# A change to a kernel

A Trainium2 kernel in raw Bass. Each change is traced through the code before it is run; then its result is given, and at the end why.

## The inputs

From the reference program:

~~~python
kernel_name = 'mk_hybrid_d1_jaxref_r8_817ec0'
~~~

The reference program's inputs, by name, type and shape:

~~~text
L0_attn_a_data: float32 [2, 512, 512]
L0_attn_a_mask: int32 [512, 512]
L0_attn_a_weight: float32 [512, 512]
L0_attn_a_bias: float32 [512]
L0_attn_b_in_proj_w: float32 [18560, 512]
L0_attn_b_conv_w: float32 [10240, 1, 4]
L0_attn_b_conv_b: float32 [10240]
L0_attn_b_dt_bias: float32 [128]
L0_attn_b_A_log: float32 [128]
L0_attn_b_D: float32 [128]
L0_attn_b_norm_w: float32 [8192]
L0_attn_b_out_proj_w: float32 [512, 8192]
L0_ffn_gate_w: int32 [512, 1792]
L0_ffn_gate_z: int32 [4, 1792]
L0_ffn_gate_s: float32 [4, 1792]
L0_ffn_up_w: int32 [512, 1792]
L0_ffn_up_z: int32 [4, 1792]
L0_ffn_up_s: float32 [4, 1792]
L0_ffn_down_w: int32 [1792, 512]
L0_ffn_down_z: int32 [14, 512]
L0_ffn_down_s: float32 [14, 512]
~~~

## The kernel

This version passes the check below. Parts that the changes do not touch are left out, as marked.

~~~python
from contextlib import ExitStack
import concourse.bass as bass
from concourse import mybir
# ... lines 4 to 10 stand in the diff
AX_X = mybir.AxisListType.X
B, S, D = 2, 512, 512
T = B * S // P
KT = D // P
LN_EPS = 1e-5
BLK = 32
I = 1792
IT = I // P
PAIRS = IT // 2
GU = 2 * KT * P
H, HD, NS, CS = 128, 64, 128, 128
G = 8
INNER = H * HD
# ... lines 24 to 26 left out
CPB = S // CS
HG = H // G
PAD = TAPS - 1
QG = HG // 2
PAIR = 2 * HD
JP = INNER // PAIR
K = B * JP
OFFC = CPB - 1
HALF = 4
# ... lines 36 to 42 stand in the diff
        def scope():
            inner = ExitStack()
            def sb(name, shape, dt=F32):
                return inner.enter_context(nc.sbuf_tensor(name, shape, dt))
            return inner, sb
        def banks(name):
            inner = ExitStack()
            return inner, [inner.enter_context(nc.psum_tensor(f"{name}{i}", [P, 512], F32)) for i in range(8)]
        banks_ctx, bank = banks("bank")
        ident = ctx.enter_context(nc.sbuf_tensor("ident", [P, P], F32))
        tri = ctx.enter_context(nc.sbuf_tensor("tri", [P, P], F32))
        ones = ctx.enter_context(nc.sbuf_tensor("ones", [P, P], F32))
# ... lines 55 to 90 left out
        def norm_center_act(act, n, t):
# ... lines 92 to 94 left out
            nc.scalar.activation(n.xn[:, t % n.depth], n.x[:, t], ACT.Identity, bias=n.shift[:, t:t + 1],
                                 scale=n.rstd[:, t:t + 1]).then_inc(n.xn_done, 1)
# ... lines 97 to 104 left out
        def norm_high(act, n, t):
            act.wait_ge(n.turned, t + 1)
            nc.scalar.activation(n.lnt[:, 0, :, t * P:(t + 1) * P],
                                 n.banks[t % len(n.banks)][:].rearrange("p (k c) -> p k c", k=KT),
                                 ACT.Copy).then_inc(n.hi_done, 1)
        def norm_low(dve, n, t):
            dve.wait_ge(n.hi_done, t + 1)
            nc.vector.tensor_tensor(n.lnt[:, 1, :, t * P:(t + 1) * P],
                                    n.banks[t % len(n.banks)][:].rearrange("p (k c) -> p k c", k=KT),
                                    n.lnt[:, 0, :, t * P:(t + 1) * P].bitcast(F32),
                                    ALU.subtract).then_inc(n.lo_done, 1)
        x_sb_ctx = ExitStack()
        xr = x_sb_ctx.enter_context(nc.sbuf_tensor("xr", [P, T, D], F32))
        ysq = x_sb_ctx.enter_context(nc.sbuf_tensor("ysq", [P, B * S], F32))
        eps_row = x_sb_ctx.enter_context(nc.sbuf_tensor("eps_row", [P, T], F32))
        x_row = x_sb_ctx.enter_context(nc.sbuf_tensor("x_row", [P, D], F32))
        def sb_x(name, shape, dt=F32):
            return x_sb_ctx.enter_context(nc.sbuf_tensor(name, shape, dt))
# ... lines 123 to 125 left out
        class FfnTiles:
# ... lines 127 to 151 left out
            def load_gu(self, sp, p, j):
                def row(a):
                    return a[bass.ds(2 * p + j, 1)]
                sp.dma_start(self.gu_q[j][:], row(gu_w).rearrange("o p c -> p (o c)")).then_inc(self.gu_loaded[j], 16)
                sp.dma_start(self.gu_zr[j][:], row(gu_z).to_broadcast([P, GU])).then_inc(self.gu_loaded[j], 16)
                sp.dma_start(self.gu_sr[j][:], row(gu_s).to_broadcast([P, GU])).then_inc(self.gu_loaded[j], 16)
            def load_dn(self, sp, p, j):
                def row(a):
                    return a[bass.ds(2 * p + j, 1)]
                sp.dma_start(self.dn_q[:, j], row(dn_w).rearrange("o p c -> p (o c)")).then_inc(self.dn_loaded[j], 16)
                sp.dma_start(self.dn_zr[:, j], row(dn_z).to_broadcast([P, D])).then_inc(self.dn_loaded[j], 16)
                sp.dma_start(self.dn_sr[:, j], row(dn_s).to_broadcast([P, D])).then_inc(self.dn_loaded[j], 16)
        def ffn(name, tiles, dst, lead, following=None):
# ... lines 165 to 173 left out
            g_mm, u_mm, silu_done = sem(name + "_g_mm"), sem(name + "_u_mm"), sem(name + "_silu_done")
# ... lines 175 to 199 left out
            def vector(dve):
# ... lines 201 to 232 left out
                def body(p, last, first=False):
# ... lines 234 to 250 left out
                    def add(t):
# ... lines 252 to 329 left out
            def tensor(pe):
                def body(p, last, first=False):
                    for j in range(2):
                        for half in range(2):
# ... lines 334 to 340 left out
                            for part, dst, done in ((0, g_bank, g_mm), (1, u_bank, u_mm)):
                                if first and u == 0 and part == 1:
                                    lead.tensor_up(pe, n)
                                for i, (k, (a, b)) in enumerate((k, ab) for k in range(KT) for ab in PASSES):
# ... lines 345 to 347 left out
                                    mm = nc.tensor.matmul(dst[half][:], gu[:, j, b, c:c + P],
# ... lines 349 to 352 left out
                    def down(t):
# ... lines 354 to 357 left out
                        for i, (j, (a, b)) in enumerate((j, ab) for j in range(2) for ab in PASSES):
                            mm = nc.tensor.matmul(dn_bank[t % 4][:], h[:, j, a, t * P:(t + 1) * P], dn[:, j, b],
# ... lines 360 to 372 left out
        NR, WR, WOR, OR = 2, 4, 2 * HALF - 1, 2 * HALF
        scope_a, sb = scope()
# ... lines 375 to 383 left out
        early, sb = scope()
# ... lines 385 to 393 left out
        f1 = FfnTiles("f1", xr, bank)
        na.lnt = f1.lnt
        scope_w, sb = scope()
# ... lines 397 to 399 left out
        class Mixing:
# ... lines 401 to 404 left out
            mm, bias_lo, res = sem("a_mm"), sem("a_bias_lo"), sem("a_res")
# ... lines 406 to 437 left out
            def vector(self, dve, n, sub_gu, scale_gu, deq_gu):
                def scale(m, i):
# ... lines 440 to 464 left out
                for k in range(KT):
                    on = block_on[:, k * self.NB:(k + 1) * self.NB]
                    nc.vector.tensor_tensor(wa_raw[:, k].rearrange("p (n c) -> p n c", c=BLK),
                                            wa_raw[:, k].rearrange("p (n c) -> p n c", c=BLK),
                                            on.rearrange("p (m o) -> p m o", o=1).to_broadcast([P, self.NB, BLK]),
                                            ALU.mult).then_inc(self.masked, 1)
# ... lines 471 to 517 left out
            def scalar(self, act, n, high_gu):
# ... lines 519 to 524 left out
                def high_w(k):
                    act.wait_ge(self.masked, k + 1)
                    nc.scalar.activation(wa[:, 0, k], wa_raw[:, k], ACT.Copy).then_inc(self.hi, 1)
                act.wait_ge(consts_zero, 4)
                nc.scalar.activation(share[:], ones[:], ACT.Copy, scale=1.0 / P).then_inc(self.hi, 1)
# ... lines 530 to 541 left out
                nc.scalar.activation(bias_r[:, 0], bias_sb[:], ACT.Copy).then_inc(self.hi, 1)
# ... lines 543 to 562 left out
            def mix(self, pe, t):
# ... lines 564 to 577 left out
                last.then_inc(self.mm, 1)
# ... lines 579 to 607 left out
                pe.wait_ge(self.res, T)
        scope_w.close()
        f1.scope.close()
        acc = xr
# ... lines 612 to 617 stand in the diff
        psum = ExitStack()
        RING = [psum.enter_context(nc.psum_tensor(f"ring{i}", [P, 512], F32)) for i in range(3)]
        ARG = psum.enter_context(nc.psum_tensor("arg", [P, 2, S], F32))
        XT = psum.enter_context(nc.psum_tensor("xt", [P, S], F32))
        ST = psum.enter_context(nc.psum_tensor("st", [P, S], F32))
        YT = psum.enter_context(nc.psum_tensor("yt", [P, S], F32))
        xc = sb("xc", [P, 3, S])
        sz = sb("sz", [P, 3, S])
# ... lines 626 to 633 stand in the diff
        scope_q.close()
        ce = sb("ce", [P, 2, 2, OFFC * CS])
        em = sb("em", [P, 2, S])
        x_dt = sb("x_dt", [P, S])
        x_dec = sb("x_dec", [P, OFFC * PAIR])
        state = sb("state", [P, OFFC, PAIR])
        y = sb("y", [P, 2, S])
        scope_p, sbp = scope()
        pre = sbp("pre", [P, B * S])
# ... lines 643 to 655 stand in the diff
        wo = sb("wo", [P, WOR, 2, D], F32R)
        ygs = sb("ygs", [P, OR, 2, S], F32R)
        scope_s.close()
        early.close()
        nm.banks, nm.lnt, nm.xn = RING + [ARG[:, 0], ARG[:, 1], XT, ST, YT], lnt, m_xn
# ... lines 661 to 681 stand in the diff
        yg_done, yg_hi, yg_lo = sem("yg_done"), sem("yg_hi"), sem("yg_lo")
        out_mm, acc_done = sem("out_mm"), sem("acc_done")
        NG = K // QG
        def need(eng, s, n):
            if n > 0:
                eng.wait_ge(s, n)
        def batch(k):
            return k // JP
        def pair(k):
            return k % JP
# ... lines 692 to 696 left out
        def units_of(k):
            if k < 0:
                return [("b", 0), ("c", 0), ("x", 0), ("z", 0), ("x", 1), ("z", 1), ("x", 2)]
            if k < 2:
                return [("z", 2)] if k == 1 else []
            return ([("x", k + 1), ("z", k + 1)] if k + 1 < K else []) + bc_units(k)
# ... lines 703 to 707 left out
        RINGED = {}
# ... lines 709 to 724 left out
        RING_AT = sorted(RINGED, key=RINGED.get)
# ... lines 726 to 740 left out
        def w_tile(unit):
            kind, i = unit
# ... lines 743 to 745 left out
        def unit_batch(unit):
            kind, i = unit
# ... lines 748 to 750 left out
        class Mixer:
            def load_early(self, sp):
# ... lines 753 to 760 left out
                sp.dma_start(a_neg[:], a_log.to_broadcast([P, H])).then_inc(a_in, 16)
            def vector_sums(self, dve, added):
# ... lines 763 to 765 left out
                def scale(i):
# ... lines 767 to 785 left out
                scale(2)
# ... lines 787 to 789 left out
                scale(3)
            def tensor_sums(self, pe, down):
# ... lines 792 to 794 left out
                norm_turn(pe, nm, 1)
                down(6)
                down(7)
# ... lines 798 to 805 stand in the diff
                        sp.wait_ge(w_lo, u - NR + 1)
# ... lines 807 to 820 stand in the diff
                    sp.dma_start(ce[:, k % 2], e_t[h:h + 2, b * S + CS:(b + 1) * S]
                                 .rearrange("(o h) t -> o h t", o=1).to_broadcast([P, 2, OFFC * CS]))\
                        .then_inc(e_loaded[k % 2], 16)
# ... lines 824 to 844 stand in the diff
                        tiles.load_gu(sp, 0, 0)
                    if 1 <= k < K:
                        load_out(k - 1 if k < K - 1 else K - 1)
                    if k == K - 2:
                        load_out(K - 2)
                    for t in range(CPB):
                        if k == END_AT - 4 + END_STEP * t:
                            sp.wait_ge(f1.stored, 16 * T)
                            need(sp, end_done, t)
                            sp.dma_start(x_row[:], x_mid[t * P:(t + 1) * P, :]).then_inc(x_row_in, 16)
                sp.dma_start(tiles.x_end[:], x_mid.rearrange("(t p) d -> p t d", p=P)[:, CPB:T]).then_inc(e_x, 16)
# ... lines 856 to 859 left out
            def tensor(self, pe, n):
                def ring_free(banked):
                    at = RINGED[banked] - 3
                    if at < 0:
                        return
                    kind, i = RING_AT[at]
                    if kind in ("x", "b", "c"):
                        pe.wait_ge(conv_done, CONVED[kind, i] + 1)
                    elif kind == "z":
# ... lines 869 to 871 left out
                def project(unit):
                    u, b, dst = UNIT[unit], unit_batch(unit), ring_bank(unit)
                    ring_free(unit)
                    pe.wait_ge(w_lo, u + 1)
                    for i, (k, (wp, xp)) in enumerate((k, ab) for k in range(KT) for ab in PASSES):
                        mm = nc.tensor.matmul(dst[:], w_sb[:, u % WR, wp, k * P:(k + 1) * P],
                                              lnt[:, xp, k, b * S:(b + 1) * S],
                                              start=(i == 0), stop=(i == 3 * KT - 1))
                    mm.then_inc(prj_mm, 1)
                def gram(n):
                    pe.wait_ge(silu_bc, n + 1)
                    if n:
# ... lines 884 to 889 stand in the diff
                                              bc[:, n % 2, 1, c * CS:(c + 1) * CS], start=True, stop=True)
                    mm.then_inc(gram_mm, 1)
                def turn_b(n):
                    pe.wait_ge(silu_bc, n + 1)
# ... lines 894 to 922 stand in the diff
                        pe.wait_ge(gt_done, k // QG + 2)
                    for c in range(CPB):
                        mm = nc.tensor.transpose(XT[:, c * CS:(c + 1) * CS], xc[:, k % 3, c * CS:(c + 1) * CS],
                                                 ident[:])
                    mm.then_inc(xt_mm, 1)
                def states(k):
# ... lines 929 to 935 stand in the diff
                    for c in range(OFFC):
                        mm = nc.tensor.matmul(ST[:, c * PAIR:(c + 1) * PAIR],
                                              b_tok[:, k // QG % 2, c * NS:(c + 1) * NS],
                                              x_dec[:, c * PAIR:(c + 1) * PAIR], start=True, stop=True)
                    mm.then_inc(st_mm, 1)
                def outputs(k):
                    pe.wait_ge(em_done, k + 1)
# ... lines 943 to 945 left out
                    need(pe, y_done, k)
                    if k == 0:
                        pe.wait_ge(gt_done, 1)
                    for c in range(CPB):
                        for h in range(2):
                            at = (2 * c + h) * HD
                            mm = nc.tensor.matmul(YT[h * HD:(h + 1) * HD, c * CS:(c + 1) * CS],
# ... lines 953 to 956 left out
                        for h in range(2):
                            mm = nc.tensor.matmul(YT[h * HD:(h + 1) * HD, c * CS:(c + 1) * CS],
# ... lines 959 to 961 left out
                    mm.then_inc(yt_mm, 1)
                def project_out(i, t):
# ... lines 964 to 967 left out
                    for m, (j, (yp, wp)) in enumerate((j, ab) for j in range(HALF * i, HALF * (i + 1))
                                                      for ab in PASSES):
                        mm = nc.tensor.matmul(dst[:], ygs[:, j % OR, yp, t * P:(t + 1) * P], wo[:, j % WOR, wp],
                                              start=(m == 0), stop=(m == 3 * HALF - 1))
                    mm.then_inc(out_mm, 1)
                def square_sums(b):
                    pe.wait_ge(ysq_done, JP * (b + 1))
# ... lines 975 to 977 left out
                    else:
                        pe.wait_ge(em_done, K)
                        dst = ARG[:, 0, 0:CPB]
                    for t in range(CPB):
                        at = b * S + t * P
                        mm = nc.tensor.matmul(dst[:, t:t + 1], ysq[:, at:at + P], ones[:, 0:1], start=True, stop=True)
                    mm.then_inc(ssq_mm, 1)
                def project_dt(b):
                    pe.wait_ge(nm.lo_done, 4 * b + 4)
                    pe.wait_ge(wdt_lo, 1)
                    for i, (k, (wp, xp)) in enumerate((k, ab) for k in range(KT) for ab in PASSES):
                        mm = nc.tensor.matmul(ARG[:, b], wdt[:, wp, k * P:(k + 1) * P], lnt[:, xp, k, b * S:(b + 1) * S],
                                              start=(i == 0), stop=(i == 3 * KT - 1))
                    mm.then_inc(dt_mm, 1)
                def turn_dt():
                    pe.wait_ge(pre_done, 2 * B + 1)
                    for b in range(B):
                        for c in range(CPB):
                            at = b * S + c * CS
                            mm = nc.tensor.transpose((XT, ST)[b][:, c * H:(c + 1) * H], dt_h[:, at:at + CS], ident[:])
                        mm.then_inc(dtt_mm, 1)
                def cumulate():
                    for b in range(B):
                        pe.wait_ge(adt_done, b + 1)
                        for c in range(CPB):
# ... lines 1003 to 1023 stand in the diff
                project(("b", 0))
                project_dt(1)
                project(("c", 0))
                project(("x", 0))
# ... lines 1028 to 1040 stand in the diff
                    if 2 <= k < K - 1:
                        project(("x", k + 1))
# ... lines 1043 to 1050 stand in the diff
                        turn_x(k)
                    for g in gram_in(k):
                        turn_b(g)
                    if 2 <= k < K - 1:
                        project(("z", k + 1))
                    for unit in bc_units(k):
                        project(unit)
# ... lines 1058 to 1066 left out
                    if k == K:
                        pe.wait_ge(em_done, K)
# ... lines 1069 to 1087 left out
            def scalar(self, act, n, high_gu):
                def w_high(unit):
# ... lines 1090 to 1092 left out
                    nc.scalar.activation(w_sb[:, u % WR, 0], w_raw[:, u % NR], ACT.Copy).then_inc(w_hi, 1)
                def tap(unit):
                    kind, i = unit
# ... lines 1096 to 1100 left out
                    else:
                        need(act, ce_done, QG * (i - 1))
                        dst = bc[:, i % 2, "bc".index(kind)]
                    nc.scalar.activation(dst, ring_bank(unit)[:], ACT.Identity, bias=cb[:, tile:tile + 1],
                                         scale=cw[:, tile, PAD:PAD + 1]).then_inc(tap_done, 1)
                def activate_x(k):
                    act.wait_ge(conv_done, CONVED["x", k] + 1)
                    nc.scalar.activation(xc[:, k % 3], xc[:, k % 3], ACT.Silu).then_inc(silu_x, 1)
                def activate_z(k):
                    act.wait_ge(prj_mm, UNIT["z", k] + 1)
                    need(act, yg_lo, k - 2)
                    nc.scalar.activation(sz[:, k % 3], ring_bank(("z", k))[:], ACT.Silu).then_inc(silu_z, 1)
                def activate_bc(n):
                    act.wait_ge(conv_done, CONVED["c", n] + 1)
                    part = bc[:, n % 2].rearrange("p i t -> p (i t)")
                    nc.scalar.activation(part, part, ACT.Silu).then_inc(silu_bc, 1)
                def copy_btok(n):
                    act.wait_ge(btok_mm, n + 1)
                    need(act, st_mm, QG * (n - 1))
# ... lines 1120 to 1128 stand in the diff
                    act.wait_ge(yg_done, k + 1)
                    nc.scalar.activation(y[:, k % 2], y[:, k % 2], ACT.Square).then_inc(y2_done, 1)
                def y_high(k):
                    act.wait_ge(yg_done, k + 1)
                    if k >= OR:
                        act.wait_ge(out_mm, CPB * ((k - OR) // HALF + 1))
                    nc.scalar.activation(ygs[:, k % OR, 0], sz[:, k % 3], ACT.Copy).then_inc(yg_hi, 1)
                def wo_high(j):
# ... lines 1137 to 1139 left out
                    nc.scalar.activation(wo[:, j % WOR, 0], wo_raw[:, j % 2], ACT.Copy).then_inc(wo_hi, 1)
                act.wait_ge(m_w, 96)
                nc.scalar.activation(wdt[:, 0], wdt_raw[:], ACT.Copy).then_inc(wdt_hi, 1)
# ... lines 1143 to 1163 left out
                nc.scalar.activation(a_neg[:], a_neg[:], ACT.Exp).then_inc(softplus, 1)
# ... lines 1165 to 1167 left out
                for b in range(B):
                    act.wait_ge(dt_mm, b + 1)
                    part = slice(b * S, (b + 1) * S)
                    nc.scalar.activation(low[:, part], ARG[:, b], ACT.Abs, bias=dtb_col[:, 0:1]).then_inc(pre_done, 1)
                    nc.scalar.activation(pre[:, part], ARG[:, b], ACT.Relu, bias=dtb_col[:, 0:1]).then_inc(pre_done, 1)
                act.wait_ge(pre_done, 2 * B)
# ... lines 1174 to 1209 stand in the diff
                    nc.scalar.activation(part, part, ACT.Sqrt).then_inc(root_done, 1)
                for k in range(STEPS):
                    if k == SUM_AT + 2:
                        factor_root(0)
# ... lines 1214 to 1216 left out
                    ahead = units_of(k + 1)
# ... lines 1218 to 1263 left out
            def vector(self, dve, n, sub_gu, scale_gu, deq_gu):
                def conv(unit):
                    kind, i = unit
# ... lines 1267 to 1270 left out
                    for j in reversed(range(PAD)):
# ... lines 1272 to 1274 left out
                        nc.vector.scalar_tensor_tensor(out=dst[:, d:S], in0=src[:, 0:S - d],
                                                       scalar=cw[:, tile, j:j + 1], in1=dst[:, d:S],
                                                       op0=ALU.mult, op1=ALU.add)\
                            .then_inc(conv_part if d < PAD else conv_done, 1)
                def mask_gram(n):
                    dve.wait_ge(gram_mm, n + 1)
                    nc.vector.tensor_tensor(
                        gt[:, n % 2].rearrange("p (c l) -> p c l", l=CS),
                        gram_bank(n)[:].rearrange("p (c l) -> p c l", l=CS),
                        tri[:].rearrange("p (o l) -> p o l", o=1).to_broadcast([P, CPB, CS]),
                        ALU.mult).then_inc(gt_done, 1)
                def by_head(a, n):
                    return a.rearrange("p c (h o) -> p (c h) o", o=1).to_broadcast([P, n, HD])
# ... lines 1288 to 1294 stand in the diff
                                            XT[:, 0:OFFC * PAIR].rearrange("p (m q) -> p m q", q=HD),
                                            by_head(dec_q[:, k], 2 * OFFC), ALU.mult)\
                        .then_inc(xdec_done, 1)
                    need(dve, yt_mm, k)
                    nc.vector.tensor_tensor(x_dt[:].rearrange("p (m q) -> p m q", q=HD),
                                            XT[:].rearrange("p (m q) -> p m q", q=HD),
                                            by_head(dt_q[:, k], 2 * CPB), ALU.mult).then_inc(xdt_done, 1)
                def carry(k):
                    dve.wait_ge(st_mm, k + 1)
                    if k == 0:
                        dve.wait_ge(last_done, 1)
                    need(dve, yt_mm, k)
                    nc.vector.tensor_copy(state[:, 0], ST[:, 0:PAIR]).then_inc(st_part, 1)
                    for c in range(1, OFFC):
                        dve.wait_ge(st_part, (2 * OFFC - 2) * k + 2 * c - 1)
                        for h in range(2):
                            at = 2 * pair(k) + h
# ... lines 1312 to 1319 left out
                def decay_c(k):
# ... lines 1321 to 1323 left out
                    nc.vector.tensor_tensor(ce[:, k % 2], ce[:, k % 2],
                                            c_off.rearrange("p (o t) -> p o t", o=1)
                                            .to_broadcast([P, 2, OFFC * CS]), ALU.mult).then_inc(ce_done, 1)
                def mask_em(k):
                    dve.wait_ge(exp_done, k + 1)
                    dve.wait_ge(gt_done, k // QG + 1)
                    need(dve, yt_mm, k)
                    nc.vector.tensor_tensor(
                        em[:], ARG[:],
                        gt[:, k // QG % 2].rearrange("p (o t) -> p o t", o=1).to_broadcast([P, 2, S]),
                        ALU.mult).then_inc(em_done, 1)
                def gate(k):
# ... lines 1336 to 1338 left out
                    nc.vector.scalar_tensor_tensor(out=y[:, k % 2], in0=xc[:, k % 3], scalar=d_col[:, j:j + 1],
                                                   in1=YT[:], op0=ALU.mult, op1=ALU.add).then_inc(y_done, 1)
                    dve.wait_ge(y_done, k + 1)
                    dve.wait_ge(silu_z, k + 1)
                    nc.vector.scalar_tensor_tensor(out=sz[:, k % 3], in0=y[:, k % 2],
                                                   scalar=nw[:, j:j + 1], in1=sz[:, k % 3],
                                                   op0=ALU.mult, op1=ALU.mult).then_inc(yg_done, 1)
                def y_low(k):
                    dve.wait_ge(yg_hi, k + 1)
                    nc.vector.tensor_tensor(ygs[:, k % OR, 1], sz[:, k % 3], ygs[:, k % OR, 0].bitcast(F32), ALU.subtract).then_inc(yg_lo, 1)
                def accumulate(i, t):
                    at = batch(HALF * i) * CPB + t
# ... lines 1351 to 1353 left out
                    if HALF * i % JP == 0:
                        dve.wait_ge(f1.stored, 16 * T)
                        nc.vector.tensor_copy(acc[:, at], ring_bank(("out", (i, t)))[:]).then_inc(acc_done, 1)
                    else:
                        nc.vector.tensor_tensor(acc[:, at], acc[:, at], ring_bank(("out", (i, t)))[:], ALU.add)\
# ... lines 1359 to 1364 stand in the diff
                for b in range(B):
                    dve.wait_ge(dtt_mm, b + 1)
                    nc.vector.scalar_tensor_tensor(
                        out=a_dt[:, b].rearrange("p (c h) -> p c h", h=H),
                        in0=(XT, ST)[b][:].rearrange("p (c h) -> p c h", h=H), scalar=-1.0,
                        in1=a_neg[:].rearrange("p (o h) -> p o h", o=1).to_broadcast([P, CPB, H]),
# ... lines 1371 to 1394 stand in the diff
                        dve.wait_ge(st_mm, SUM_AT + 1)
                    src = ARG[:, 0, 0:CPB] if b else ST[:, OFFC * PAIR:OFFC * PAIR + CPB]
                    nc.vector.tensor_scalar(eps_row[:, b * CPB:(b + 1) * CPB], src, 1.0 / INNER, LN_EPS,
                                            ALU.mult, ALU.add).then_inc(mean_done, 1)
                def factor(b):
                    dve.wait_ge(root_done, b + 1)
                    part = eps_row[:, b * CPB:(b + 1) * CPB]
                    nc.vector.reciprocal(part, part).then_inc(factor_done, 1)
                def end_tile(t):
                    b = t // CPB
                    dve.wait_ge(acc_done, CPB * (JP // HALF * (b + 1) - 1) + t % CPB + 1)
# ... lines 1406 to 1412 left out
                    nc.vector.scalar_tensor_tensor(out=acc[:, t], in0=acc[:, t], scalar=eps_row[:, t:t + 1], in1=x,
                                                   op0=ALU.mult, op1=ALU.add).then_inc(end_done, 1)
# ... lines 1415 to 1487 left out
            def gpsimd(self, pool, n, low_gu):
                def w_low(unit):
                    u = UNIT[unit]
                    pool.wait_ge(w_hi, u + 1)
                    nc.gpsimd.tensor_tensor(w_sb[:, u % WR, 1], w_raw[:, u % NR], w_sb[:, u % WR, 0].bitcast(F32),
                                            ALU.subtract).then_inc(w_lo, 1)
                def wo_low(j):
                    pool.wait_ge(wo_hi, j + 1)
                    nc.gpsimd.tensor_tensor(wo[:, j % WOR, 1], wo_raw[:, j % 2], wo[:, j % WOR, 0].bitcast(F32),
                                            ALU.subtract).then_inc(wo_lo, 1)
                def sum_squares(k):
                    part = ysq[:, batch(k) * S:(batch(k) + 1) * S]
                    pool.wait_ge(y2_done, k + 1)
                    need(pool, ysq_done, k)
                    if pair(k) == 0:
# ... lines 1503 to 1515 stand in the diff
                w_low(("c", 0))
                w_low(("x", 0))
                w_low(("z", 0))
# ... lines 1519 to 1532 stand in the diff
                        w_low(unit)
                    for j in wo_of(k):
                        wo_low(j)
                    for unit in ahead[1:2]:
# ... lines 1537 to 1544 left out
        mixing_part = ffn("f1", f1, x_mid, Mixing(), mixer)
# ... lines 1546 to 1570 left out
def kernel(**inputs):
# ... lines 1572 to 1585 left out
    arrays = {
# ... lines 1587 to 1593 left out
        "dt_bias": get("attn_b_dt_bias").reshape(1, H),
        "a_log": get("attn_b_A_log").reshape(1, H),
# ... lines 1596 to 1598 left out
        "gu_w": np.concatenate([tiles(get("ffn_gate_w"), P), tiles(get("ffn_up_w"), P)], axis=2),
        "gu_z": np.concatenate([groups(get("ffn_gate_z"), P), groups(get("ffn_up_z"), P)], axis=1),
        "gu_s": np.concatenate([groups(get("ffn_gate_s"), P), groups(get("ffn_up_s"), P)], axis=1),
        "dn_w": get("ffn_down_w").reshape(IT, P, D),
        "dn_z": get("ffn_down_z"),
        "dn_s": get("ffn_down_s"),
    }
    nc = bacc.Bacc("TRN2", target_bir_lowering=False, num_devices=1)
    args = {n: nc.dram_tensor(n, a.shape, mybir.dt.from_np(a.dtype), kind="ExternalInput").ap()
# ... lines 1608 to 1615 stand in the diff
~~~

## The check

Each version is built for the chip and then run in the instruction-level simulator with its race detector on. The run must end, and the outputs must be finite and agree with the reference within bounds. A version can fail by a data race, a semaphore race, a deadlock, NaN or inf, wrong values, a read of memory that it has not written, or a refusal by the build. The simulator fills memory that was never written with NaN and refuses most reads of bytes that still belong to an earlier tile.

## Change 1, to the kernel above

~~~diff
--- before.py
+++ after.py
@@ -4,7 +4,6 @@
 P = 128
 F32 = mybir.dt.float32
 F32R = mybir.dt.float32r
-BF16 = mybir.dt.bfloat16
 I32 = mybir.dt.int32
 ALU = mybir.AluOpType
 ACT = mybir.ActivationFunctionType
@@ -36,7 +35,7 @@
 TPS = CPB // HALF
 PASSES = ((0, 0), (0, 1), (1, 0))
 def build(nc, x_in, mask_t, wa_t, bias_a, w_in, conv_w, conv_b, dt_bias, a_log, d_res, norm_w, w_out,
-          gu_w, gu_z, gu_s, dn_w, dn_z, dn_s, x_mid, e_t, a_parts, out):
+          gu_w, gu_z, gu_s, dn_w, dn_z, dn_s, x_mid, e_t, c_t, out):
     with ExitStack() as ctx:
         def sem(name):
             return ctx.enter_context(nc.semaphore(name))
@@ -612,6 +611,7 @@
         scope_s, sb = scope()
         lnt = sb("m_lnt", [P, 2, KT, T * P], F32R)
         dt_q = sb("dt_q", [P, K, CPB, 2])
+        cum_q = sb("cum_q", [P, K, CPB, 2])
         dec_q = sb("dec_q", [P, K, OFFC, 2])
         e_last = sb("e_last", [P, B, OFFC - 1, H])
         banks_ctx.close()
@@ -626,8 +626,7 @@
         bc = sb("bc", [P, 2, 2, S])
         gt = sb("gt", [P, 2, S])
         b_tok = sb("b_tok", [P, 2, OFFC * NS])
-        a_left = sb("a_left", [P, 2, S], BF16)
-        a_right = sb("a_right", [P, 2, S], BF16)
+        cum_b = sb("cum_b", [P, 2, S])
         scope_q, sbq = scope()
         m_xn = sbq("m_xn", [P, 4, D])
         wdt = sbq("wdt", [P, 2, KT * P], F32R)
@@ -643,13 +642,10 @@
         low = sbp("low", [P, B * S])
         dt_h = sbp("dt_h", [P, B * S])
         a_dt = sbp("a_dt", [P, B, CPB * H])
-        cum = sbp("cum", [P, T, CS])
-        diff = sbp("diff", [P, T, CS])
-        dec_h = sbp("dec_h", [P, B * S])
+        cum = sbp("cum", [P, B * S])
         e_cum = sbp("e_cum", [P, B * S])
-        rest = sbp("rest", [P, B * S])
-        parts = sbp("parts", [P, 3, B * S], BF16)
-        e_end = sbp("e_end", [P, T])
+        later = sbp("later", [P, P])
+        gap_p = sbp("gap_p", [P, 14 * P + 8])
         a_neg = sbp("a_neg", [P, H])
         scope_p.close()
         wo_raw = sb("wo_raw", [P, 2, D])
@@ -661,21 +657,20 @@
         a_in, wdt_hi, wdt_lo = sem("a_log_loaded"), sem("wdt_hi"), sem("wdt_lo")
         dt_mm, pre_done = sem("dt_mm"), sem("pre_done")
         softplus, dtt_mm = sem("softplus"), sem("dtt_mm")
-        adt_done, cum_mm, cum_done = sem("adt_done"), sem("cum_mm"), sem("cum_done")
-        cum_exp = sem("cum_exp")
-        dect_mm, decq_done = sem("dect_mm"), sem("decq_done")
-        diag_done, last_mm, last_done = sem("diag_done"), sem("last_mm"), sem("last_done")
-        parts_done, rest_done = sem("parts_done"), sem("rest_done")
-        parts_stored, e_stored = sem("parts_stored"), sem("e_stored")
+        adt_done, dtq_done, later_done = sem("adt_done"), sem("dtq_done"), sem("later_done")
+        cum_mm, cum_done, cum_exp = sem("cum_mm"), sem("cum_done"), sem("cum_exp")
+        cumq_mm, cumq_done = sem("cumq_mm"), sem("cumq_done")
+        dec_mm, dec_exp, decq_done = sem("dec_mm"), sem("dec_exp"), sem("decq_done")
+        last_mm, last_done = sem("last_mm"), sem("last_done")
+        c_stored, e_stored = sem("c_stored"), sem("e_stored")
         wo_loaded = [sem(f"wo_loaded{j}") for j in range(2)]
-        a_loaded = [sem(f"a_loaded{j}") for j in range(2)]
+        c_loaded = sem("c_loaded")
         e_loaded = [sem(f"e_loaded{j}") for j in range(2)]
-        a_ones = sem("a_ones")
         w_hi, w_lo, wo_hi, wo_lo = sem("w_hi"), sem("w_lo"), sem("wo_hi"), sem("wo_lo")
         prj_mm, tap_done, conv_part, conv_done = sem("prj_mm"), sem("tap_done"), sem("conv_part"), sem("conv_done")
         silu_x, silu_z, silu_bc = sem("silu_x"), sem("silu_z"), sem("silu_bc")
         gram_mm, btok_mm, gt_done, btok_done = sem("gram_mm"), sem("btok_mm"), sem("gt_done"), sem("btok_done")
-        arg_mm, arg_clamped, exp_done, em_done = sem("arg_mm"), sem("arg_clamped"), sem("exp_done"), sem("em_done")
+        arg_clamped, exp_done, em_done = sem("arg_clamped"), sem("exp_done"), sem("em_done")
         xt_mm, xdt_done, xdec_done = sem("xt_mm"), sem("xdt_done"), sem("xdec_done")
         st_mm, st_part, st_done, ce_done = sem("st_mm"), sem("st_part"), sem("st_done"), sem("ce_done")
         yt_mm, y_done, y2_done, ysq_done = sem("yt_mm"), sem("y_done"), sem("y2_done"), sem("ysq_done")
@@ -798,8 +793,8 @@
                 norm_turn(pe, nm, 2)
                 norm_turn(pe, nm, 3)
             def sync(self, sp, tiles):
-                def load_units(k):
-                    for unit in units_of(k):
+                def load_units(units):
+                    for unit in units:
                         u = UNIT[unit]
                         if u < NR:
                             continue
@@ -807,14 +802,11 @@
                         sp.dma_start(w_raw[:, u % NR], w_in[w_tile(unit)]).then_inc(w_loaded[u % NR], 16)
                 def load_args(k):
                     b, h = batch(k), 2 * pair(k)
-                    sp.wait_ge(a_ones, 4)
-                    need(sp, arg_mm, k - 1)
-                    for g in range(2):
-                        at = 32 * g
-                        sp.dma_start(a_right[at:at + 3, k % 2], a_parts[0:3, h + g, b * S:(b + 1) * S])\
-                            .then_inc(a_loaded[k % 2], 16)
-                        sp.dma_start(a_left[at + 3:at + 6, k % 2], a_parts[0:3, h + g, b * S:(b + 1) * S])\
-                            .then_inc(a_loaded[k % 2], 16)
+                    need(sp, arg_clamped, k)
+                    sp.dma_start(cum_b[:], c_t[h:h + 2, b * S:(b + 1) * S]
+                                 .rearrange("(o h) t -> o h t", o=1).to_broadcast([P, 2, S])).then_inc(c_loaded, 16)
+                def load_decay(k):
+                    b, h = batch(k), 2 * pair(k)
                     if k == 0:
                         sp.wait_ge(e_stored, 16)
                     need(sp, yt_mm, k - 1)
@@ -824,21 +816,22 @@
                 def load_out(j):
                     need(sp, wo_lo, j - 1)
                     sp.dma_start(wo_raw[:, j % 2], w_out[pair(j)]).then_inc(wo_loaded[j % 2], 16)
-                load_units(-1)
-                for i in range(3):
-                    if i == 2:
-                        load_units(1)
-                    sp.wait_ge(parts_done, i + 1)
-                    sp.dma_start(a_parts[i], parts[:, i]).then_inc(parts_stored, 16)
-                sp.wait_ge(cum_exp, 3)
+                load_units(units_of(-1)[0:6])
+                sp.wait_ge(cum_done, B)
+                sp.dma_start(c_t, cum[:]).then_inc(c_stored, 16)
+                load_units(units_of(-1)[6:])
+                sp.wait_ge(c_stored, 16)
+                load_args(0)
+                sp.wait_ge(cum_exp, 1)
                 sp.dma_start(e_t, e_cum[:]).then_inc(e_stored, 16)
-                sp.wait_ge(parts_stored, 16 * 3)
-                load_args(0)
+                load_units(units_of(1))
+                load_decay(0)
                 for k in range(K):
                     if k > 0:
-                        load_units(k + 1)
+                        load_units(units_of(k + 1))
                     if k + 1 < K:
                         load_args(k + 1)
+                        load_decay(k + 1)
                     if k == K - 1:
                         sp.wait_ge(prj_mm, NU)
                         sp.wait_ge(conv_done, len(CONVED))
@@ -884,6 +877,8 @@
                         k = QG * (n - 1) + 5
                         pe.wait_ge(xdec_done, k + 1)
                         pe.wait_ge(xdt_done, k + 1)
+                    else:
+                        pe.wait_ge(decq_done, 1)
                     dst = gram_bank(n)
                     for c in range(CPB):
                         mm = nc.tensor.matmul(dst[:, c * CS:(c + 1) * CS], bc[:, n % 2, 0, c * CS:(c + 1) * CS],
@@ -894,29 +889,16 @@
                     if n:
                         pe.wait_ge(st_done, QG * (n - 1) + 5)
                     else:
-                        pe.wait_ge(cum_done, B)
+                        pe.wait_ge(last_done, 1)
                     dst = btok_bank(n)
                     for c in range(OFFC):
                         mm = nc.tensor.transpose(dst[:, c * CS:(c + 1) * CS], bc[:, n % 2, 0, c * CS:(c + 1) * CS],
                                                  ident[:])
                     mm.then_inc(btok_mm, 1)
-                def arguments(k):
-                    pe.wait_ge(a_loaded[k % 2], 64 * (k // 2 + 1))
-                    need(pe, em_done, k)
-                    if k == 0:
-                        pe.wait_ge(btok_done, 1)
-                        pe.wait_ge(decq_done, B)
-                    for c in range(CPB):
-                        for g in range(2):
-                            rows = slice(32 * g, 32 * g + 6)
-                            mm = nc.tensor.matmul(ARG[:, g, c * CS:(c + 1) * CS],
-                                                  a_left[rows, k % 2, c * CS:(c + 1) * CS],
-                                                  a_right[rows, k % 2, c * CS:(c + 1) * CS], start=True, stop=True)
-                    mm.then_inc(arg_mm, 1)
                 def turn_x(k):
                     pe.wait_ge(silu_x, k + 1)
                     if k == 0:
-                        pe.wait_ge(decq_done, B)
+                        pe.wait_ge(cumq_done, 1)
                     need(pe, xdec_done, k)
                     need(pe, xdt_done, k)
                     if k % QG == 6 and k // QG + 1 < NG:
@@ -929,7 +911,7 @@
                     pe.wait_ge(xdec_done, k + 1)
                     pe.wait_ge(btok_done, k // QG + 1)
                     if k == 0:
-                        pe.wait_ge(last_done, 1)
+                        pe.wait_ge(cumq_done, B)
                     need(pe, st_done, k)
                     for n in gram_in(k):
                         pe.wait_ge(btok_done, n + 1)
@@ -1003,21 +985,24 @@
                             mm = nc.tensor.matmul(ARG[:, b, c * CS:(c + 1) * CS], a_dt[:, b, c * H:(c + 1) * H], tri[:],
                                                   start=True, stop=True)
                         mm.then_inc(cum_mm, 1)
-                def spread_last():
-                    pe.wait_ge(diag_done, B)
-                    pe.wait_ge(adt_done, 2 * B)
-                    nc.tensor.matmul(ST[:], ones[:], pre[:, 0:B * (OFFC - 1) * H], start=True, stop=True)\
-                        .then_inc(last_mm, 1)
-                def turn_dec():
-                    pe.wait_ge(rest_done, 4)
-                    pe.wait_ge(adt_done, 2 * B)
+                def cumulate_by_token(b):
+                    pe.wait_ge(adt_done, b + 1)
+                    pe.wait_ge(dtq_done, b + 1)
+                    nc.tensor.matmul((XT, ST)[b][:], tri[:], a_dt[:, b], start=True, stop=True).then_inc(cumq_mm, 1)
+                def sum_later(b):
+                    pe.wait_ge(later_done, 1)
+                    pe.wait_ge(adt_done, b + 1)
+                    if b:
+                        pe.wait_ge(cum_done, 1)
+                    nc.tensor.matmul((YT, ARG[:, 0])[b][:, 0:OFFC * H], later[:], a_dt[:, b, 0:OFFC * H],
+                                     start=True, stop=True).then_inc(dec_mm, 1)
+                def sum_chunks():
                     pe.wait_ge(cum_done, B)
                     for b in range(B):
-                        for c in range(OFFC):
-                            at = b * S + c * CS
-                            mm = nc.tensor.transpose((XT, ARG[:, 0])[b][:, c * H:(c + 1) * H], dec_h[:, at:at + CS],
-                                                     ident[:])
-                        mm.then_inc(dect_mm, 1)
+                        at = b * (OFFC - 1) * H
+                        mm = nc.tensor.matmul(ARG[:, 1, at:at + (OFFC - 1) * H], ones[:], a_dt[:, b, H:OFFC * H],
+                                              start=True, stop=True)
+                    mm.then_inc(last_mm, 1)
                 project_dt(0)
                 for t in range(4, T):
                     norm_turn(pe, nm, t)
@@ -1028,13 +1013,16 @@
                 turn_dt()
                 project(("z", 0))
                 cumulate()
+                for b in range(B):
+                    cumulate_by_token(b)
+                sum_later(0)
                 project(("x", 1))
+                sum_later(1)
+                sum_chunks()
                 project(("z", 1))
-                project(("x", 2))
                 gram(0)
                 turn_b(0)
-                turn_dec()
-                spread_last()
+                project(("x", 2))
                 for k in range(STEPS):
                     if k == 1:
                         project(("z", 2))
@@ -1043,8 +1031,6 @@
                     if K - 1 <= k <= K:
                         for i, t in out_tiles(k):
                             project_out(i, t)
-                    if k < K:
-                        arguments(k)
                     if 1 <= k <= K:
                         outputs(k - 1)
                     if k < K:
@@ -1120,9 +1106,19 @@
                     nc.scalar.activation(b_tok[:, n % 2], btok_bank(n)[:, 0:OFFC * NS], ACT.Copy)\
                         .then_inc(btok_done, 1)
                 def exponent(k):
-                    act.wait_ge(arg_mm, k + 1)
+                    act.wait_ge(c_loaded, 16 * (k + 1))
+                    need(act, em_done, k)
+                    if k == 0:
+                        act.wait_ge(cumq_done, B)
+                        act.wait_ge(btok_done, 1)
+                        act.wait_ge(decq_done, B)
+                    for h in range(2):
+                        for c in range(CPB):
+                            at = slice(c * CS, (c + 1) * CS)
+                            clamp = nc.scalar.activation(ARG[:, h, at], cum_b[:, h, at], ACT.Relu, scale=-1.0,
+                                                         bias=cum_q[:, k, c, h:h + 1])
+                    clamp.then_inc(arg_clamped, 1)
                     part = ARG[:].rearrange("p h t -> p (h t)")
-                    nc.scalar.activation(part, part, ACT.Relu, scale=-1.0).then_inc(arg_clamped, 1)
                     act.wait_ge(arg_clamped, k + 1)
                     nc.scalar.activation(part, part, ACT.Exp, scale=-1.0).then_inc(exp_done, 1)
                 def square(k):
@@ -1174,36 +1170,37 @@
                 nc.scalar.activation(low[:], low[:], ACT.Exp, scale=-1.0).then_inc(softplus, 1)
                 act.wait_ge(softplus, 2)
                 nc.scalar.activation(low[:], low[:], ACT.Ln, bias=1.0).then_inc(softplus, 1)
+                for b in range(B):
+                    act.wait_ge(dtt_mm, b + 1)
+                    nc.scalar.activation(dt_q[:, b * JP:(b + 1) * JP],
+                                         (XT, ST)[b][:].rearrange("p (c j h) -> p j c h", c=CPB, h=2), ACT.Copy)\
+                        .then_inc(dtq_done, 1)
                 w_high(("x", 1))
                 tap(("c", 0))
                 tap(("x", 0))
+                for b in range(B):
+                    act.wait_ge(cum_mm, b + 1)
+                    nc.scalar.activation(cum[:, b * S:(b + 1) * S], ARG[:, b], ACT.Copy).then_inc(cum_done, 1)
                 w_high(("z", 1))
                 activate_z(0)
                 activate_bc(0)
                 for b in range(B):
-                    act.wait_ge(cum_mm, b + 1)
-                    nc.scalar.activation(cum[:, b * CPB:(b + 1) * CPB].rearrange("p c l -> p (c l)"), ARG[:, b], ACT.Copy)\
-                        .then_inc(cum_done, 1)
+                    act.wait_ge(cumq_mm, b + 1)
+                    nc.scalar.activation(cum_q[:, b * JP:(b + 1) * JP],
+                                         (XT, ST)[b][:].rearrange("p (c j h) -> p j c h", c=CPB, h=2), ACT.Copy)\
+                        .then_inc(cumq_done, 1)
+                activate_x(0)
+                act.wait_ge(cum_done, B)
+                nc.scalar.activation(e_cum[:], cum[:], ACT.Exp).then_inc(cum_exp, 1)
+                for b in range(B):
+                    act.wait_ge(dec_mm, b + 1)
+                    part = (YT, ARG[:, 0])[b][:, 0:OFFC * H]
+                    nc.scalar.activation(part, part, ACT.Exp).then_inc(dec_exp, 1)
+                act.wait_ge(last_mm, 1)
+                nc.scalar.activation(e_last[:].rearrange("p b c h -> p (b c h)"), ARG[:, 1], ACT.Exp).then_inc(last_done, 1)
                 w_high(("x", 2))
-                act.wait_ge(cum_done, B)
-                nc.scalar.activation(parts[:, 0], cum[:].rearrange("p c l -> p (c l)"), ACT.Copy).then_inc(parts_done, 1)
-                for b in range(B):
-                    nc.scalar.activation(dt_q[:, b * JP:(b + 1) * JP],
-                                         (XT, ST)[b][:].rearrange("p (c j h) -> p j c h", c=CPB, h=2), ACT.Copy)\
-                        .then_inc(adt_done, 1)
-                activate_x(0)
-                nc.scalar.activation(e_end[:], cum[:, :, CS - 1], ACT.Exp).then_inc(cum_exp, 1)
-                act.wait_ge(rest_done, 2)
-                nc.scalar.activation(parts[:, 1], rest[:], ACT.Copy).then_inc(parts_done, 1)
-                act.wait_ge(rest_done, 1)
-                nc.scalar.activation(diff[:], diff[:], ACT.Exp).then_inc(cum_exp, 1)
-                act.wait_ge(rest_done, 3)
-                nc.scalar.activation(parts[:, 2], rest[:], ACT.Copy).then_inc(parts_done, 1)
-                nc.scalar.activation(e_cum[:], cum[:].rearrange("p c l -> p (c l)"), ACT.Exp).then_inc(cum_exp, 1)
                 tap(("x", 1))
                 copy_btok(0)
-                act.wait_ge(last_mm, 1)
-                nc.scalar.activation(e_last[:].rearrange("p b c h -> p (b c h)"), ST[:], ACT.Copy).then_inc(last_done, 1)
                 def factor_root(b):
                     act.wait_ge(mean_done, b + 1)
                     part = eps_row[:, b * CPB:(b + 1) * CPB]
@@ -1288,7 +1285,6 @@
                 def scale_x(k):
                     dve.wait_ge(xt_mm, k + 1)
                     if k == 0:
-                        dve.wait_ge(adt_done, 2 * B)
                         dve.wait_ge(decq_done, B)
                     need(dve, st_mm, k)
                     nc.vector.tensor_tensor(x_dec[:].rearrange("p (m q) -> p m q", q=HD),
@@ -1359,6 +1355,7 @@
                             .then_inc(acc_done, 1)
                 for t in range(4, T):
                     norm_low(dve, nm, t)
+                nc.vector.tensor_scalar(later[:], tri[:], -1.0, 1.0, ALU.mult, ALU.add).then_inc(later_done, 1)
                 conv(("b", 0))
                 dve.wait_ge(softplus, 3)
                 nc.vector.tensor_tensor(dt_h[:], pre[:], low[:], ALU.add).then_inc(pre_done, 1)
@@ -1371,24 +1368,14 @@
                         op0=ALU.mult, op1=ALU.mult).then_inc(adt_done, 1)
                 conv(("c", 0))
                 conv(("x", 0))
-                dve.wait_ge(cum_done, B)
-                nc.vector.tensor_tensor(diff[:], cum[:, :, CS - 1:CS].to_broadcast([P, T, CS]), cum[:],
-                                        ALU.subtract).then_inc(rest_done, 1)
-                dve.wait_ge(parts_done, 1)
-                nc.vector.tensor_tensor(rest[:], cum[:].rearrange("p c l -> p (c l)"), parts[:, 0], ALU.subtract)\
-                    .then_inc(rest_done, 1)
-                dve.wait_ge(parts_done, 2)
-                dve.wait_ge(rest_done, 2)
-                nc.vector.tensor_tensor(rest[:], rest[:], parts[:, 1], ALU.subtract).then_inc(rest_done, 1)
-                dve.wait_ge(cum_exp, 2)
-                nc.vector.tensor_tensor(dec_h[:], diff[:].rearrange("p c l -> p (c l)"), dt_h[:], ALU.mult)\
-                    .then_inc(rest_done, 1)
+                for b in range(B):
+                    dve.wait_ge(dec_exp, b + 1)
+                    dve.wait_ge(dtq_done, b + 1)
+                    nc.vector.tensor_tensor(
+                        dec_q[:, b * JP:(b + 1) * JP],
+                        (YT, ARG[:, 0])[b][:, 0:OFFC * H].rearrange("p (c j h) -> p j c h", c=OFFC, h=2),
+                        dt_q[:, b * JP:(b + 1) * JP, 0:OFFC], ALU.mult).then_inc(decq_done, 1)
                 mask_gram(0)
-                for b in range(B):
-                    dve.wait_ge(dect_mm, b + 1)
-                    nc.vector.tensor_copy(dec_q[:, b * JP:(b + 1) * JP],
-                                          (XT, ARG[:, 0])[b][:, 0:OFFC * H].rearrange("p (c j h) -> p j c h", c=OFFC, h=2))\
-                        .then_inc(decq_done, 1)
                 def factor_mean(b):
                     dve.wait_ge(ssq_mm, b + 1)
                     if b == 0:
@@ -1503,13 +1490,6 @@
                         nc.gpsimd.tensor_copy(part, y[:, k % 2]).then_inc(ysq_done, 1)
                     else:
                         nc.gpsimd.tensor_tensor(part, part, y[:, k % 2], ALU.add).then_inc(ysq_done, 1)
-                pool.wait_ge(f1.u_mm, 4 * PAIRS)
-                for g in range(2):
-                    rows = slice(32 * g, 32 * g + 6)
-                    nc.gpsimd.memset(a_left[rows], 1.0).then_inc(a_ones, 1)
-                    pool.wait_ge(a_ones, 2 * g + 1)
-                    nc.gpsimd.memset(a_right[rows], -1.0).then_inc(a_ones, 1)
-                    pool.wait_ge(a_ones, 2 * g + 2)
                 pool.wait_ge(wdt_hi, 1)
                 nc.gpsimd.tensor_tensor(wdt[:, 1], wdt_raw[:], wdt[:, 0].bitcast(F32), ALU.subtract).then_inc(wdt_lo, 1)
                 w_low(("b", 0))
@@ -1519,14 +1499,6 @@
                 w_low(("x", 1))
                 w_low(("z", 1))
                 w_low(("x", 2))
-                pool.wait_ge(cum_exp, 1)
-                pool.wait_ge(pre_done, 2 * B + 1)
-                for b in range(B):
-                    at = b * (OFFC - 1)
-                    part = pre[:].rearrange("p (c h) -> p c h", h=H)[:, at:at + OFFC - 1]
-                    nc.gpsimd.tensor_tensor(part, ident[:].rearrange("p (o h) -> p o h", o=1).to_broadcast([P, OFFC - 1, H]),
-                                            e_end[:, b * CPB + 1:b * CPB + OFFC].rearrange("p (c o) -> p c o", o=1)
-                                            .to_broadcast([P, OFFC - 1, H]), ALU.mult).then_inc(diag_done, 1)
                 for k in range(STEPS):
                     ahead = units_of(k + 1)
                     for unit in ahead[0:1]:
@@ -1608,8 +1580,8 @@
             for n, a in arrays.items()}
     x_mid = nc.dram_tensor("x_mid", (B * S, D), F32, kind="Internal").ap()
     e_t = nc.dram_tensor("e_t", (H, B * S), F32, kind="Internal").ap()
-    a_parts = nc.dram_tensor("a_parts", (3, H, B * S), BF16, kind="Internal").ap()
+    c_t = nc.dram_tensor("c_t", (H, B * S), F32, kind="Internal").ap()
     out = nc.dram_tensor("out", (B * S, D), F32, kind="ExternalOutput").ap()
-    build(nc, **args, x_mid=x_mid, e_t=e_t, a_parts=a_parts, out=out)
+    build(nc, **args, x_mid=x_mid, e_t=e_t, c_t=c_t, out=out)
     r = run_bass_kernel_spmd(nc, [arrays], core_ids=[0])
     return r.results[0]["out"].reshape(B, S, D)
~~~

### Trace

1. Hunks in order.
 - BF16 goes and `a_parts` becomes `c_t`.
 - `cum_q` is added before `dec_q`. `a_left`/`a_right` give way to `cum_b`.
 - Scope p: `cum` is reshaped; `diff`, `dec_h`, `rest`, `parts` and `e_end` go; `later` and `gap_p` come.
 - Semaphores: `dtq_done`, `later_done`, `cumq_*`, `dec_mm`, `dec_exp`, `c_stored`, `c_loaded` arrive. `arg_mm`, `parts_*`, `rest_done`, `diag_done`, `a_ones` go.
 - SP: prologue order changes and `load_args` loads `cum_b`; `load_decay` is split off.
 - PE: `arguments`, `spread_last` and `turn_dec` go. `cumulate_by_token`, `sum_later` and `sum_chunks` write XT/ST, YT/ARG0 and ARG1. `project(("x", 2))` moves after `turn_b(0)`.
 - ACT: prologue is rewritten and `exponent` makes 8 Relu pieces.
 - DVE: `later` and the `dec_q` product. Pool: memsets with their `f1.u_mm` wait go, and so does the diagonal block.
 - DRAM: `c_t` is (H, B*S) F32.

2. Mathematics. `cumulate` gives cum[h,l] = sum over s of a_dt[s,h]·tri[s,l], so tri[s,l] is 1 for s ≤ l. `cumulate_by_token` with `tri[:]` stationary gives cum[l,(c h)] in 512 columns, one bank. `later = 1 - tri` is 1 for s > l, so `sum_later` gives cum_end − cum[l], over 3·128 = 384 columns. Its Exp times `dt_q` is the old `dec_h`. `sum_chunks` takes columns H:OFFC*H, chunks 1 and 2, into 256 columns per batch. The old `e_end` used chunks b*CPB+1 and +2. These agree. Two starts in bank ARG1 clear only written-bits, and nothing accumulates there.

3. `exponent(k)`: Relu(−cum_b[l] + cum_q[s]), then Exp(−·), gives exp(cum[l]−cum[s]) for l ≥ s. `cum_q[:, k, c, h:h+1]` has k = 64b + j, with source column 128c + 2j + h. `c_t[h:h+2]` with h = 2·pair(k) names the same heads. The pieces cover [0,512) for both heads. The `[P,1]` bias is a legal ScalarE operand.

4. Do eight Relus with one increment order the Exp? `clamp` is the last of eight on ACT. The Trainium skill's page on PSUM calls the ScalarE queue strict FIFO, and the increment fires on completion of the last. The Exp waits `arg_clamped, k + 1`. The first seven rest on in-order completion of one engine; no second engine is involved. The same count protects `cum_b`: `load_args(1)` waits `arg_clamped` 1, `load_args(127)` waits 127. Every piece of exponent(k−1) precedes its reload.

5. XT/ST reuse. `turn_dt` fills them; DVE reads under `dtt_mm` and increments `adt_done`; ACT reads and increments `dtq_done`. `cumulate_by_token(b)` waits b+1 on both. ACT then reads under `cumq_mm`. `turn_x(0)` waits `cumq_done` 1 for XT, `states(0)` waits `cumq_done` 2 for ST. No reader is left uncovered.

6. YT and ARG. YT last held norm tile 7, freed by `nm.lo_done` 8 in `project_dt(1)`. `sum_later(0)` writes it, ACT exponentiates under `dec_mm` 1, DVE multiplies under `dec_exp` 1. `gram(0)` waits `decq_done` 1, which matches `outputs(0)` waiting `gt_done` 1 for YT. `sum_later(1)` writes ARG0 after `cum_done` 1; `sum_chunks` writes ARG1 after `cum_done` 2. `turn_b(0)` waits `last_done` 1, matching a bank ARG1 (the `btok_bank` body is left out). `exponent(0)` waits `btok_done` 1, `decq_done` 2 and `cumq_done` 2, covering both banks.

7. Ring order: z0, x1, z1, x2 is still the relative order. If the hidden `gram_bank(0)` is YT and `btok_bank(0)` is ARG1, as the waits imply, moving x2 alters no ring slot.

8. Prologue cycle? SP loads u = 2..5, waiting `w_lo` up to 4, before `cum_done` 2. ACT reaches the cum copies needing x1 only. PE reaches `cumulate` after z0. SP then loads x2 with `w_lo` 5. ACT's w_high z1 uses a load issued before the wait. `dec_mm` 2 needs project x1, then e_last needs `sum_chunks`; both precede z1 on PE. PE z1 needs conv x0 on DVE, which precedes the `dec_exp` wait. ACT's w_high x2 follows `cum_exp`, while its load needs only `c_stored`'s predecessor `cum_done`. No cycle.

9. Steady state. At k = 50 SP waits `arg_clamped` 51 before `load_decay(51)` and `load_out(49)`. Previously it waited `arg_mm` 50 and `yt_mm` 50. If ACT took wo_high(49) before exponent(50) in step 50, this would lock. The order in ACT's loop is left out. `load_units(51)` itself needs only `arg_clamped` 50, so unit loads do not lock.

10. DMA reads. `cum` is read after `cum_done` 2. `load_args(0)` follows `c_stored` 16, `load_decay(0)` follows `e_stored` 16. Wo slots 3 and 4 overlay `cum` and `e_cum`; their writes follow `wo_loaded`, issued by SP after those waits.

11. Operand shapes. The dec product is [P,64,3,2], three free dimensions. The skill's scalar-operand page describes a three-pattern 3-D form, and one start address covers partitions. Only one input is PSUM. It fits. `dt_q` is ordered by `dtq_done`, `dec_q` by `decq_done` B in `scale_x`.

12. Space and overlay. Scope s before scope q: −4096 (a_left/right) + 4096 (cum_q) + 4096 (cum_b) = +4096 bytes. Through `ygs` the visible scope is 162816 bytes, was 158720. The full total cannot be formed with the early scope left out, though the visible and inferable parts run close to 208 KiB. `a_neg`: scope p before it is 16384 + 4096 + 4096 + 512 + 7200 = 32288, was 43040, so its address falls by 6656 net. It is loaded early, so it must clear the f1 tiles, whose sizes are left out. `gap_p` (1800 floats) exists only to hold it up.

13. Removed Pool wait `f1.u_mm, 4 * PAIRS`. Pool's next write is `wdt[:, 1]`, guarded by `wdt_hi` 1 from ACT. `wdt` rises by 4096 over the f1 area. ACT writes `wdt[:, 0]` after its own f1 work and `m_w` 96. Which f1 tile lies there is unseen, so this stays a risk.

14. `later` reads `tri` on DVE earlier than `mask_gram` did; DVE is then past all of f1 and norm tile 7. The setup waits of `tri` are left out. PE reads `later` under `later_done` 1.

15. Weighing: every printed handover closes, and the arithmetic matches. The riskiest new access is the single `cum_b`, closed by `need(sp, arg_clamped, k)`. What remains are overlay and space risks: first the race on f1 bytes by `a_neg` or `wdt`, then a build refusal. The forecast is a pass.

Verdict before the run: it passes the check (chance of passing: 72 in 100).

### Result

The version failed with a data race.

~~~text
PsumBankConflict: PSUM bank conflict (core 0): Activation READ(xt) and the earlier DVE READ(xt) both use PSUM bank 5, partitions 0-31, and nothing orders them: the earlier instruction is DVE instruction #300 and engine Activation is only synchronized with DVE instructions through #299.
Prior Instruction I-2070 : DVE TensorScalarPtr wait:S[dtt_mm]>=1 out=[dt.float32@a_dt_set:[[1024, 128], [1, 512]]] in=[dt.float32@xt_set:[[512, 128], [1, 512]], -1, dt.float32@a_neg_set:[[128, 128], [0, 4], [1, 128]]] op0=AluOpType.mult reverse0=False op1=AluOpType.mult reverse1=False apply_transpose=False is_tensor_scalar_addr=False is_scalar_tensor_tensor=True is_tensor_tensor_scan=False negate_second_output=False  update:S[adt_done]++1
Current Instruction I-9110 : ACT Activation wait:S[dtt_mm]>=1 out=[dt.float32@dt_q_set:[[1024, 128], [1, 512]]] in=[dt.float32@xt_set:[[512, 128], [2, 64], [128, 4], [1, 2]], 0, 1, 0] func=ActivationFunctionType.Copy  update:S[dtq_done]++1
~~~

## Trying a fix

The message pairs DVE instruction #300, `I-2070`, the `a_dt` product reading XT, with ACT `I-9110`, the `dt_q` copy reading XT. Both wait only `dtt_mm` 1, so both may read bank 5 together; by the Trainium skill's PSUM page, even two engines' reads collide in one bank and quadrant. The old ACT copies followed `cum_done` B, hence `cum_mm` and `adt_done`. The change moved them ahead of that chain, keeping `act.wait_ge(dtt_mm, b + 1)`. ST has the same gap at b = 1. Step 5 covers only the later writers. A repair must order the pair per batch: ACT waits `adt_done` b+1, incremented by the DVE reader. Delaying DVE instead would put `a_dt` behind `dtq_done`. Other printed ACT and DVE users of YT and ARG are already chained.

~~~diff
--- before.py
+++ after.py
@@ -1173,4 +1173,5 @@
                 for b in range(B):
                     act.wait_ge(dtt_mm, b + 1)
+                    act.wait_ge(adt_done, b + 1)
                     nc.scalar.activation(dt_q[:, b * JP:(b + 1) * JP],
                                          (XT, ST)[b][:].rearrange("p (c j h) -> p j c h", c=CPB, h=2), ACT.Copy)\
~~~

The DVE product increments `adt_done` after its XT or ST read, so each ACT copy now follows it. No cycle arises: reaching `dtt_mm` already requires DVE's conv of b0 and `dt_h`, and the products need nothing from the delayed copies. The total of `adt_done` stays 2 and no space changes. The conflict stopped the run early, so an overlay race or the left-out order of `wo_high` against `exponent` may still show; a pass is more likely. Chance of passing: 80 in 100.

The patched version passed the check.

The run passed, so the added order closes both pairs and no other fault stopped it; the version was not run on a chip. The patch cures the fault and gives up only the unsafe overlap of the two reads. The kept `dtt_mm` wait is implied by `adt_done`. No printed place needs the same mend. One correction to the try: the change did not keep `act.wait_ge(dtt_mm, b + 1)`. It added that line; the old copy loop had no wait in it.

## Why change 1 failed

The rule is that of the Trainium skill's PSUM page: two engines on one bank and quadrant conflict, reads against reads included. Before the change these copies stood behind `act.wait_ge(cum_done, B)`, and `cumulate` runs on PE only after `adt_done`, so DVE's reads were finished. The page measured ScalarE and VectorE reads together raising `PSUM_COLLISION` and mostly returning wrong data. A chip would be harmed whenever the reads overlap. This kernel was not run on one.

The trace in hindsight. Step 5 visited the place and went wrong. It wrote "DVE reads under `dtt_mm` and increments `adt_done`; ACT reads and increments `dtq_done`", then "No reader is left uncovered". It checked the readers against the writer before them and the writer after them, and asked for no order between the two readers. The added `act.wait_ge(dtt_mm, b + 1)` beside DVE's `dve.wait_ge(dtt_mm, b + 1)`, both on `(XT, ST)[b]`, showed the conflict before the run.

The waits that the moved copy lost were never listed. Step 15's "every printed handover closes" falls with step 5.

The recount of step 12 holds: 162816 bytes, 43040 against 32288, and the net 6656. The space and overlay risks in steps 12 and 13, and the possible lock in step 9, did not show in the simulator: the patched version keeps those lines and passed.

To carry over. When a PSUM read is moved earlier or to a wait shared with another engine, list every reader and writer of that bank in the quadrants it reads, and find the wait that orders each pair of engines, reads against reads included. Check which waits the old position implied through other engines.
